# A change to a kernel

A Trainium2 kernel in raw Bass. Each change is traced through the code before it is run; then its result is given, and at the end why.

## The inputs

From the reference program:

~~~python
kernel_name = 'mk_gnn_preln_d1_gnn_r8_358d78'
_drawn_inputs = setup_inputs
def setup_inputs(seed: int=0):
    np.random.seed(seed)
    _w = jnp.asarray
    def _rec_inputs():
        import jax
        import jax.numpy as jnp
        _gk = jax.random.key(seed)
        x = -4.129e-05 + 1 * jax.random.normal(jax.random.fold_in(_gk, 1), (6250, 128), jnp.float32)
        src = jax.random.randint(jax.random.fold_in(_gk, 2), (200000,), 0, 6250, jnp.int32)
        dst = jax.random.randint(jax.random.fold_in(_gk, 3), (200000,), 0, 6250, jnp.int32)
        _o = jnp.argsort(dst, stable=True)
        src = src[_o]
        dst = dst[_o]
        edge_type_16 = jax.random.randint(jax.random.fold_in(_gk, 12), (200000,), 0, 16, jnp.int32)
        return (x, src, dst, edge_type_16)
    x, src, dst, edge_type_16 = _rec_inputs()
    def _L0_gnn_setup():
        import jax, jax.numpy as jnp
        import numpy as np
        N_NODES = 6250
        N_REL = 16
        EMB = 128
        N_BASES = 16
        N_EDGES = 125000
        key = jax.random.key(seed)
        ks = jax.random.split(key, 9)
        src = jax.random.randint(ks[0], (N_EDGES,), 0, N_NODES)
        rel = jax.random.randint(ks[1], (N_EDGES,), 0, N_REL)
        dst = jax.random.randint(ks[2], (N_EDGES,), 0, N_NODES)
        embeddings = jax.random.normal(ks[3], (N_NODES, EMB), dtype=jnp.float32)
        tokeys = jax.random.normal(ks[4], (EMB, EMB), dtype=jnp.float32) / np.sqrt(EMB)
        toqueries = jax.random.normal(ks[5], (EMB, EMB), dtype=jnp.float32) / np.sqrt(EMB)
        relations = jax.random.normal(ks[6], (N_REL, EMB), dtype=jnp.float32)
        comps = jax.random.normal(ks[7], (N_REL, N_BASES), dtype=jnp.float32) / np.sqrt(N_BASES)
        bases_w = jax.random.normal(ks[8], (N_BASES, EMB, EMB), dtype=jnp.float32) / np.sqrt(EMB)
        return {'src': src, 'rel': rel, 'dst': dst, 'embeddings': embeddings, 'tokeys': tokeys, 'toqueries': toqueries, 'relations': relations, 'comps': comps, 'bases_w': bases_w}
    _L0_gnn_all = _L0_gnn_setup()
    _L0_gnn_in = {k: v for k, v in _L0_gnn_all.items() if k in ('tokeys', 'toqueries', 'relations', 'comps', 'bases_w')}
    del _L0_gnn_all
    return {'x': x, 'src': src, 'dst': dst, 'edge_type_16': edge_type_16, 'L0_gnn_tokeys': _L0_gnn_in['tokeys'], 'L0_gnn_toqueries': _L0_gnn_in['toqueries'], 'L0_gnn_relations': _L0_gnn_in['relations'], 'L0_gnn_comps': _L0_gnn_in['comps'], 'L0_gnn_bases_w': _L0_gnn_in['bases_w']}
def setup_inputs(seed=0):
    import zlib
    import numpy as np
    out = dict(_drawn_inputs(seed))
    spreads = {}
    factors = {}
    for name, (base, spread) in spreads.items():
        noise = np.random.default_rng([zlib.crc32(name.encode()), seed]).standard_normal(out[name].shape)
        drawn = base * np.exp(spread * noise) if base else spread * noise
        out[name] = jnp.asarray(drawn.astype(out[name].dtype))
    for name, factor in factors.items():
        out[name] = (out[name] * factor).astype(out[name].dtype)
    return out
~~~

## The kernel

This version passes the check below. Parts that the changes do not touch are left out, as marked.

~~~python
from contextlib import ExitStack
import concourse.bass as bass
from concourse import mybir
from concourse.alu_op_type import AluOpType as ALU
ACT = mybir.ActivationFunctionType
AX = mybir.AxisListType
F32 = mybir.dt.float32
F16 = mybir.dt.float16
BF16 = mybir.dt.bfloat16
I32 = mybir.dt.int32
P = 128
EMB = 128
EPS = 1e-5
def program(nc, x, src, dst, rel, tokeys, toqueries, relations, comps, bases_w, out):
    N = x.shape[0]
    E = src.shape[0]
    R = relations.shape[0]
    NBASE = comps.shape[1]
    assert R == 16 and NBASE == 16 and x.shape[1] == EMB
    NB = -(-N // P)
    LASTN = N - (NB - 1) * P
    EP = 125
    NCOL = E // EP
    TC = 32
    NCH = NCOL // TC
    assert E == EP * NCOL and NCOL == NCH * TC
    WIN = 128
    G = 36
    BCAP = G * P
    STRIDE = 2 * BCAP
    FLOOR = 32
    NREC = NB * STRIDE
    BIG = 2048.0
    SENT = N << 11
    ZROWS = N * R + 1
    Z = nc.dram_tensor("Z_messages", (ZROWS, EMB), F32, kind="Internal").ap()
    stream = nc.dram_tensor("bucket_streams", (NREC // P, P), F32, kind="Internal").ap()
    with ExitStack() as ctx:
        def sb(name, shape, dt):
            return ctx.enter_context(nc.sbuf_tensor(name, shape, dt))
        def sem(name):
            return ctx.enter_context(nc.semaphore(name))
        bank = [ctx.enter_context(nc.psum_tensor(f"bank{i}", [P, 512], F32)) for i in range(8)]
        arena = sb("arena", [P, 3 * G * EMB], F32)
        Q = P // NBASE
        bases = arena[:, 0:EMB * EMB // Q].rearrange("p (h j) -> p h j", j=EMB)
        Gbuf = [arena[:, p * G * EMB:(p + 1) * G * EMB].rearrange("p (k i) -> p k i", k=G) for p in range(2)]
        OW = arena[:, 2 * G * EMB:3 * G * EMB].rearrange("p (k n) -> p k n", k=G)
        marks = arena[0:NB, 2 * G * EMB:3 * G * EMB]
        stage = sb("stage", [P, 8192], F32)
        raw = [stage[0:EP, k * NCOL:(k + 1) * NCOL].bitcast(I32) for k in range(5)]
        ZS = [stage[:, p * 2048:(p + 1) * 2048] for p in range(2)]
        OHS = [stage[0:EP, 4096 + p * 2048:4096 + (p + 1) * 2048].bitcast(F16)
               .rearrange("p (s t) -> p s t", s=WIN) for p in range(2)]
        OHN = [stage[:, p * G * 64:(p + 1) * G * 64].bitcast(BF16).rearrange("p (k n) -> p k n", k=G) for p in range(2)]
        HALF = NB * R // 2
        GCH = -(-NB * EMB // 512)
        gen_nloc = stage[0:EP, 0:NCOL]
        gen_rel = stage[0:EP, NCOL:2 * NCOL]
        gen_cnt = stage[:, 4 * NCOL:4 * NCOL + NB * R]
        gen_cnt_half = [gen_cnt[:, k * HALF:(k + 1) * HALF] for k in range(2)]
        gen_w = stage[:, 4 * NCOL + NB * R:4 * NCOL + 2 * NB * R]
        gen_acc = arena[:, 0:NB * EMB]
        gen_msg_flat = arena[0:EP, NB * EMB:2 * NB * EMB]
        gen_msg = gen_msg_flat.rearrange("p (b i) -> p b i", i=EMB)
        gen_picked = gen_msg_flat[:, 0:NB * R]
        gen_br_flat = arena[0:EP, 2 * NB * EMB:2 * NB * EMB + NB * R]
        gen_br = gen_br_flat.rearrange("p (b r) -> p b r", r=R)
        X = sb("X", [P, NB, EMB], F32)
# ... lines 70 to 87 left out
        OHB = [sb(f"OHB{p}", [EP, NB, TC], F16) for p in range(2)]
        SC = [sb(f"SC{p}", [EP, NB, TC], F16) for p in range(2)]
        PFS = sb("PFS", [EP, NB, TC], F16)
        M = sb("M", [EP, NB, TC], F16)
        COUNT = [sb(f"COUNT{p}", [NB, 1], F32) for p in range(2)]
        RK16 = sb("RK16", [EP, TC], F16)
        pay_all = sb("pay_all", [P, 2, TC * 2 * NB], F16)
        PAY = [pay_all[0:EP, p, :].rearrange("p (x b t) -> p x b t", t=TC, x=2) for p in range(2)]
        late = pay_all[:, :, :].rearrange("p a b -> p (a b)")
        ORT = late[:, 0:G // 2 * P].bitcast(BF16).rearrange("p (k e) -> p k e", e=P)
        BD = late[:, G // 2 * P:G // 2 * P + 2 * P].bitcast(BF16).rearrange("p (t n) -> p t n", t=2)
        own8 = late[:, G // 2 * P + 2 * P:G // 2 * P + 2 * P + 16 * P].bitcast(F32).rearrange("p (t n) -> p t n", t=8)
        DS = [sb(f"DS{p}", [P, 2 * NB], F32) for p in range(2)]
        REC = [sb(f"REC{p}", [NB, WIN], F32) for p in range(2)]
        POS = sb("POS", [NB, NCH + 1], F32)
        LIM = sb("LIM", [NB, 1], F32)
        POSI = sb("POSI", [NB, 1], I32)
        MX = sb("MX", [NB, 1], F32)
        IDXW = [sb(f"IDXW{p}", [NB, 1], I32) for p in range(2)]
        wload = sb("wload", [P, 2, EMB], F32)
        rload = sb("rload", [R, EMB + NBASE], F32)
        KQT = sb("KQT", [P, 2, EMB], F32)
# ... lines 110 to 112 left out
        QI = sb("QI", [P, 2], I32)
# ... lines 114 to 116 left out
        WT = sb("WT", [P, R, EMB], F32)
        H = sb("H", [P, EMB], F32)
        HT = [sb(f"HT{p}", [P, P], F32) for p in range(2)]
        SO = sb("SO", [P, 2 * P], F32)
        PR = [sb(f"PR{p}", [P, P], F32) for p in range(2)]
        V = sb("V", [P, NB, R], F32)
        zrow = sb("zrow", [1, EMB], F32)
        NT = sb("NT", [NB, 6], F32)
        NTI = sb("NTI", [NB, 2], I32)
        ROWI = sb("ROWI", [1, 3 * NB + 1], I32)
        upto16 = sb("upto16", [NB, NB], F32)
        PARI = sb("PARI", [NB, 2], I32)
        RL = [sb(f"RL{p}", [G, P], F32) for p in range(2)]
        RI = sb("RI", [P, G], I32)
        IDX = [sb(f"IDX{p}", [P, G], I32) for p in range(2)]
        NLI = sb("NLI", [P, 2, G], I32)
        NLF = sb("NLF", [P, G], BF16)
        INV = sb("INV", [P, G], F32)
        RRF = sb("RRF", [P, G], BF16)
        OHR = [sb(f"OHR{p}", [P, G, R], BF16) for p in range(2)]
        WC = sb("WC", [P, 6, P], F32)
        W3 = sb("W3", [P, 2, P], BF16)
        CX = sb("CX", [P, P], F32)
        VR = sb("VR", [P, 8, R], F32)
        ORD = sb("ORD", [P, G, 4, R], BF16)
        RS = sb("RS", [P, 8, R], F32)
# ... lines 143 to 145 left out
        O = [sb(f"O{p}", [P, EMB], F32) for p in range(2)]
# ... lines 147 to 153 left out
        names = """const x_in w_in bases_in edges_in kq_t kq_sb wt_mm wt_sb comps_d edge edges_done
            stat varr stdd ln ohb scan pf pfread ncount own m_sum ohs idxw mx pos pay d_mm d_sb rec_mm rec_sb scat
            h th ht so_mm so_sb prod z_mm z_sb zst0 zst1 zrow v nt nt_mm nt_row marks_sb marks_st
            rl0 rl1 rl_t ri dec nlf idx inv rrf ohn ohr ord vr cnt cm cx cs masks x3 w w3 bd tp oht lk ow gat0 gat1 acc o ost0 ost1
            pool_go pe_go iota_p
            g_edges g_prep g_mask g_cnt_mm g_counted g_idx g_rows g_turn_mm g_turned g_lk g_own g_msg
            g_sum_mm g_added g_out g_stored""".split()
        s = {n: sem("s_" + n) for n in names}
        zst = [s["zst0"], s["zst1"]]
        rl = [s["rl0"], s["rl1"]]
        gat = [s["gat0"], s["gat1"]]
        ost = [s["ost0"], s["ost1"]]
        def over_t(ap, n):
            return ap.unsqueeze(2).broadcast_to([ap.shape[0], ap.shape[1], n])
        def over_b(ap, n):
            return ap.unsqueeze(1).broadcast_to([ap.shape[0], n, ap.shape[1]])
        PIECES = [(48, 49, 2, 128), (0, 16, 1, 0), (16, 32, 7, 0), (32, 48, 0, 0)]
        NCOUNT = bank[2][0:NB, 192:193]
        iotaP = bank[4][:, 0:P]
        CNT = bank[3][:, 64:64 + P]
        VT = bank[3][:, 64 + P:64 + 2 * P]
        TPB = (5, 6, 7)
        LKB = ((0, 1), (6, 7))
        def run_steps(eng, step, last):
            for i in range(4):
                step(i, i % 2)
            with eng.Fori(2, (NB - 1) // 2) as j:
                step(j * 2, 0)
                step(j * 2 + 1, 1)
            for i in range(NB - 1, last + 1):
                step(i, i % 2)
        def dyn(i):
            return not isinstance(i, int)
        block = ctx.enter_context(nc.Block())
        @block.sync
        def _(sp):
# ... lines 190 to 202 left out
            def store_z(i, par, n=P):
                sp.wait_ge(s["z_sb"], i * 4 + 4)
                zr = Z[bass.ds(i * (P * R), n * R), :].rearrange("(p r) i -> p (r i)", r=R)
                sp.dma_start(zr, ZS[par][0:n, :]).then_inc(zst[par], 16)
            with sp.Fori(0, (NB - 1) // 2) as j:
# ... lines 208 to 211 left out
            sp.wait_ge(s["nt_row"], 1)
            bad = sp.value_load(ROWI[0:1, 3 * NB:3 * NB + 1], min_val=0, max_val=16 * NB)
            with sp.If(bad < 1):
                def bucket(b, par):
                    if dyn(b) or b < NB:
                        if dyn(b) or b >= 2:
                            sp.wait_ge(s["rl_t"], b - 1)
                        sp.dma_start(RL[par][:, :], stream[bass.ds(b * (STRIDE // P), G), :]).then_inc(rl[par], 16)
                    if dyn(b) or b >= 2:
                        store_out(b - 2, par)
                def store_out(b, par, n=P):
                    sp.wait_ge(s["o"], b + 1)
                    sp.dma_start(out[bass.ds(b * P, n), :], O[par][0:n, :]).then_inc(ost[par], 16)
                bucket(0, 0)
                bucket(1, 1)
# ... lines 227 to 245 left out
        def _(pool):
# ... lines 247 to 263 left out
            g.iota(QI[:, 0:1], [[0, 1]], base=0, channel_multiplier=1)
            g.iota(PARI[:, 0:1], [[0, 1]], base=0, channel_multiplier=1)
            g.memset(epsc[:], EPS)
            g.iota(POSI[:], [[0, 1]], base=0, channel_multiplier=STRIDE)
            g.drain().then_inc(s["const"], 1)
            pool.wait_ge(s["const"], 2)
            g.tensor_copy(POS[:, 0:1], POSI[:])
            g.memset(restart[:, :, 0:1], 0.0)
# ... lines 272 to 280 left out
            g.drain().then_inc(s["const"], 1)
            pool.wait_ge(s["const"], 3)
            g.tensor_scalar_add(LIM[:], POS[:, 0:1], float(BCAP)).then_inc(s["const"], 1)
            def scatter(i, par):
                pool.wait_ge(s["rec_sb"], i + 1)
                pool.wait_ge(s["idxw"], i + 1)
                if dyn(i) or i >= 1:
                    pool.wait_ge(s["scat"], i * 16)
                pool.sem_inc(s["pool_go"], 1)
                g.indirect_dma_start(stream, bass.IndirectOffsetOnAxis(IDXW[par][:, 0:1], 1), REC[par][:], None)\
                    .then_inc(s["scat"], 16)
            def key_query(i, par):
                pool.wait_ge(s["so_sb"], i + 1)
                if dyn(i) or i >= 2:
                    pool.wait_ge(s["rec_mm"], i - 1)
                g.tensor_tensor(PR[par][:], SO[:, 0:P], SO[:, P:2 * P], ALU.mult).then_inc(s["prod"], 1)
            def step(i, par):
                if dyn(i) or 1 <= i <= NB:
                    key_query(i - 1, 1 - par)
                if dyn(i) or 2 <= i:
                    scatter(i - 2, par)
            run_steps(pool, step, NCH + 1)
            g.memset(marks, float(SENT)).then_inc(s["marks_sb"], 1)
            pool.wait_ge(s["marks_sb"], 1)
            pool.wait_ge(s["idxw"], NCH + 1)
            pool.wait_ge(s["scat"], NCH * 16)
            g.indirect_dma_start(stream.rearrange("(a k) p -> a (k p)", k=G),
                                 bass.IndirectOffsetOnAxis(IDXW[NCH % 2][:, 0:1], 1), marks, None)\
                .then_inc(s["marks_st"], 16)
            pool.wait_ge(zst[0], 16 * ((NB + 1) // 2))
            pool.wait_ge(zst[1], 16 * (NB // 2))
            pool.wait_ge(s["zrow"], 16)
            pool.wait_ge(s["nt_row"], 1)
            bad = pool.value_load(ROWI[0:1, 3 * NB:3 * NB + 1], min_val=0, max_val=16 * NB)
            with pool.If(bad < 1):
                def gather(b, par):
                    n = pool.value_load(ROWI[0:1, bass.ds(b, 1)], min_val=FLOOR, max_val=G)
                    pool.wait_ge(s["idx"], b + 1)
                    if dyn(b) or b >= 2:
                        pool.wait_ge(s["acc"], b - 1)
                    pool.sem_inc(s["pool_go"], 1)
                    def tile(k):
                        g.indirect_dma_start(Gbuf[par][:, k, :], None, Z, bass.IndirectOffsetOnAxis(IDX[par][:, k:k + 1], 0))\
                            .then_inc(gat[par], 16)
                    def tail(k):
                        with pool.If(n > k):
                            tile(k)
                            if k + 1 < G:
                                tail(k + 1)
                    for k in range(FLOOR):
                        tile(k)
                    tail(FLOOR)
                for p in range(2):
                    g.memset(Gbuf[p], 0.0).then_inc(s["marks_sb"], 1)
                pool.wait_ge(s["marks_sb"], 3)
                gather(0, 0)
                gather(1, 1)
                with pool.Fori(1, (NB - 1) // 2) as j:
                    gather(j * 2, 0)
                    gather(j * 2 + 1, 1)
                gather(NB - 1, 0)
            with pool.If(bad > 0):
                with pool.Fori(0, NCOL) as t:
                    pool.wait_ge(s["g_idx"], t + 1)
                    pool.sem_inc(s["pool_go"], 1)
                    g.indirect_dma_start(gen_rows, None, Z, bass.IndirectOffsetOnAxis(gen_idx, 0))\
                        .then_inc(s["g_rows"], 16)
        @block.vector
        def _(dve):
            v = nc.vector
            cnt = {}
            def chain(ins, name):
                cnt[name] = cnt.get(name, 0) + 1
                ins.then_inc(s[name], 1)
                dve.wait_ge(s[name], cnt[name])
            dve.wait_ge(s["edges_in"], 48)
            SRC, DST, REL, A, B = raw
            chain(v.tensor_scalar(A, SRC, 7, None, ALU.logical_shift_right), "edge")
            v.tensor_copy(q16[:], A).then_inc(s["edges_done"], 1)
            chain(v.tensor_scalar(B, SRC, 127, None, ALU.bitwise_and), "edge")
            chain(v.tensor_scalar(SRC, DST, 1, None, ALU.logical_shift_right), "edge")
            v.tensor_scalar(hi16[:], SRC, BIG, None, ALU.subtract).then_inc(s["edges_done"], 1)
            dve.wait_ge(s["edges_done"], 2)
            chain(v.tensor_scalar(A, REL, 7, None, ALU.logical_shift_left), "edge")
            chain(v.tensor_tensor(B, A, B, ALU.bitwise_or), "edge")
            chain(v.tensor_scalar(A, DST, 1, 11, ALU.bitwise_and, ALU.logical_shift_left), "edge")
            chain(v.tensor_tensor(B, A, B, ALU.bitwise_or), "edge")
            v.tensor_scalar(lo16[:], B, BIG, None, ALU.subtract).then_inc(s["edges_done"], 1)
            dve.wait_ge(s["edges_done"], 3)
            dve.wait_ge(s["const"], 4)
            chain(v.tensor_scalar(QI[:, 1:2], QI[:, 0:1], Q - 1, None, ALU.bitwise_and), "edge")
            chain(v.tensor_copy(stats[:, 0, 0:1], QI[:, 1:2]), "edge")
            chain(v.tensor_scalar(qmask[:], iotaN[:, 0:Q], stats[:, 0, 0:1], None, ALU.is_equal), "edge")
            dve.wait_ge(s["kq_t"], 3)
            chain(v.tensor_copy(compsB[:], bank[5][:, 128:128 + R]), "edge")
            v.tensor_tensor(compsD[:], over_t(qmask[:], R), over_b(compsB[:], Q), ALU.mult).then_inc(s["comps_d"], 1)
            dve.wait_ge(s["x_in"], 32)
            for b in range(NB):
# ... lines 379 to 391 left out
            def bucket_onehot(i, par):
                if dyn(i) or i >= 2:
                    dve.wait_ge(s["m_sum"], i - 1)
                v.tensor_tensor(OHB[par][:], iotaB[:], over_b(q16[:, bass.ds(i * TC, TC)], NB), ALU.is_equal)\
                    .then_inc(s["ohb"], 1)
                dve.wait_ge(s["ohb"], i + 1)
                if dyn(i) or i >= 2:
                    dve.wait_ge(s["pf"], i * 4 - 4)
                v.tensor_tensor_scan(SC[par][:].rearrange("p b t -> p (b t)"),
                                     restart[:].rearrange("p b t -> p (b t)"),
                                     OHB[par][:].rearrange("p b t -> p (b t)"), 0.0, ALU.mult, ALU.add)\
                    .then_inc(s["scan"], 1)
            def payload(i, par):
                if dyn(i) or i >= 2:
                    dve.wait_ge(s["d_mm"], i - 1)
                for k, half in enumerate((hi16, lo16)):
                    v.tensor_tensor(PAY[par][:, k, :, :], OHB[par][:], over_b(half[:, bass.ds(i * TC, TC)], NB), ALU.mult)\
                        .then_inc(s["pay"], 1)
            def chunk_counts(i, par):
                dve.wait_ge(s["ncount"], i + 1)
                if dyn(i) or i >= 1:
                    dve.wait_ge(s["mx"], i)
                    dve.wait_ge(s["pos"], i)
                v.tensor_tensor(MX[:], COUNT[par][:], MX[:], ALU.max).then_inc(s["mx"], 1)
                v.scalar_tensor_tensor(out=POS[:, bass.ds(i + 1, 1)], in0=COUNT[par][:], scalar=POS[:, bass.ds(i, 1)],
                                       in1=LIM[:], op0=ALU.add, op1=ALU.min).then_inc(s["pos"], 1)
            def ranks(i, par):
                dve.wait_ge(s["pfread"], i * 4 + 4)
                if dyn(i) or i >= 1:
                    dve.wait_ge(s["m_sum"], i)
                v.tensor_tensor(M[:], PFS[:], OHB[par][:], ALU.mult).then_inc(s["own"], 1)
                dve.wait_ge(s["own"], i + 1)
                if dyn(i) or i >= 1:
# ... lines 425 to 429 left out
                    dve.wait_ge(s["d_mm"], i - 1)
                v.tensor_tensor(OHS[par][:], iotaS[:], over_b(RK16[:], WIN), ALU.is_equal).then_inc(s["ohs"], 1)
            def normalise(i):
                if dyn(i) or i >= 1:
                    dve.wait_ge(s["th"], i)
                v.tensor_scalar(H[:], X[:, bass.ds(i, 1), :].rearrange("p a i -> p (a i)"), mv[:, bass.ds(i, 1), 0],
                                rstd[:, bass.ds(i, 1)], ALU.subtract, ALU.mult).then_inc(s["h"], 1)
            def window_index(i, par):
                if dyn(i) or i >= 2:
                    dve.wait_ge(s["scat"], i * 16 - 16)
                v.tensor_copy(IDXW[par][:], POS[:, bass.ds(i, 1)]).then_inc(s["idxw"], 1)
            def step(i, par):
                if dyn(i) or 2 <= i:
                    window_index(i - 2, par)
                if dyn(i) or i < NB:
                    normalise(i)
                if dyn(i) or i < NCH:
                    chunk_counts(i, par)
                if dyn(i) or i + 1 < NCH:
                    bucket_onehot(i + 1, 1 - par)
                if dyn(i) or i < NCH:
                    payload(i, par)
                if dyn(i) or i < NCH:
                    ranks(i, par)
            dve.wait_ge(s["varr"], NB)
            bucket_onehot(0, 0)
            run_steps(dve, step, NCH + 1)
            dve.wait_ge(s["pos"], NCH)
            dve.wait_ge(s["scat"], NCH * 16 - 16)
            v.tensor_copy(IDXW[NCH % 2][:], POS[:, NCH:NCH + 1]).then_inc(s["idxw"], 1)
            dve.wait_ge(s["mx"], NCH)
            chain(v.tensor_tensor(NT[:, 0:1], POS[:, NCH:NCH + 1], POS[:, 0:1], ALU.subtract), "nt")
            chain(v.tensor_scalar(NTI[:, 0:1], NT[:, 0:1], float(P - 1), None, ALU.add), "nt")
            chain(v.tensor_scalar(NTI[:, 1:2], NTI[:, 0:1], 7, None, ALU.logical_shift_right), "nt")
            chain(v.tensor_scalar(NT[:, 1:2], NTI[:, 1:2], float(FLOOR), None, ALU.max), "nt")
            chain(v.tensor_scalar(PARI[:, 1:2], PARI[:, 0:1], 1, None, ALU.bitwise_and), "nt")
            chain(v.tensor_tensor(NT[:, 3:4], NT[:, 1:2], PARI[:, 1:2], ALU.mult), "nt")
            chain(v.tensor_tensor(NT[:, 2:3], NT[:, 1:2], NT[:, 3:4], ALU.subtract), "nt")
            chain(v.tensor_scalar(NT[:, 4:5], MX[:], float(WIN), None, ALU.is_gt), "nt")
            chain(v.tensor_scalar(NT[:, 5:6], NT[:, 0:1], float(BCAP), None, ALU.is_ge), "nt")
            chain(v.tensor_tensor(NT[:, 4:5], NT[:, 4:5], NT[:, 5:6], ALU.max), "nt")
            dve.wait_ge(s["nt_mm"], 1)
            v.tensor_copy(ROWI[:], bank[3][0:1, 0:3 * NB + 1]).then_inc(s["nt_row"], 1)
            dve.wait_ge(s["nt_row"], 1)
            bad = dve.value_load(ROWI[0:1, 3 * NB:3 * NB + 1], min_val=0, max_val=16 * NB)
            with dve.If(bad < 1):
                def records(b):
                    dve.wait_ge(s["rl_t"], b + 1)
                    if dyn(b) or b >= 1:
                        dve.wait_ge(s["dec"], b * 2)
                        dve.wait_ge(s["idx"], b)
                    v.tensor_copy(RI[:], bank[3][:, 0:G]).then_inc(s["ri"], 1)
                def tables(b, par):
                    dve.wait_ge(s["ri"], b + 1)
                    if dyn(b) or b >= 1:
                        dve.wait_ge(s["rrf"], b)
                    v.tensor_scalar(NLI[:, 0, :], RI[:], 127, None, ALU.bitwise_and).then_inc(s["dec"], 1)
                    v.tensor_scalar(NLI[:, 1, :], RI[:], 7, R - 1, ALU.logical_shift_right, ALU.bitwise_and)\
                        .then_inc(s["dec"], 1)
                    v.tensor_scalar(INV[:], RI[:], float(SENT), float(R), ALU.is_ge, ALU.mult).then_inc(s["inv"], 1)
                    dve.wait_ge(s["dec"], b * 2 + 2)
                    dve.wait_ge(s["inv"], b + 1)
                    if dyn(b) or b >= 1:
                        dve.wait_ge(s["ohn"], b)
                        dve.wait_ge(s["ohr"], b)
                    v.tensor_copy(NLF[:], NLI[:, 0, :]).then_inc(s["nlf"], 1)
                    v.tensor_tensor(RRF[:], NLI[:, 1, :], INV[:], ALU.add).then_inc(s["rrf"], 1)
                    dve.wait_ge(s["nlf"], b + 1)
                    dve.wait_ge(s["rrf"], b + 1)
                    if dyn(b) or b >= 2:
                        dve.wait_ge(s["ow"], b * 9 - 9)
                        dve.wait_ge(s["ord"], b - 1)
# ... lines 502 to 505 left out
                def gather_index(b, par):
                    if dyn(b) or b >= 2:
                        dve.wait_ge(s["acc"], b - 1)
                    v.tensor_scalar(IDX[par][:], RI[:], 7, None, ALU.logical_shift_right).then_inc(s["idx"], 1)
                def own_counts(b):
                    dve.wait_ge(s["cnt"], b + 1)
                    if dyn(b) or b >= 1:
                        dve.wait_ge(s["cx"], b)
                    for h in range(2):
                        v.tensor_tensor(own8[:, 4 * h:4 * h + 4, :], bank[h][:, :].rearrange("p (t n) -> p t n", t=4),
                                        over_t(T8[:, 4 * h:4 * h + 4], P), ALU.mult).then_inc(s["cm"], 1)
                    dve.wait_ge(s["cm"], b * 2 + 2)
                    if dyn(b) or b >= 1:
                        dve.wait_ge(s["cs"], b)
                    v.tensor_copy(VR[:], V[:, bass.ds(b, 1), :].broadcast_to([P, 8, R])).then_inc(s["vr"], 1)
                    v.tensor_reduce(CX[:], own8.rearrange("p t n -> p n t"), AX.X, ALU.add).then_inc(s["cx"], 1)
                def weights(b, par):
                    dve.wait_ge(s["cs"], b + 1)
                    base = 10 * b
                    def link(ins, k):
                        ins.then_inc(s["w"], 1)
                        dve.wait_ge(s["w"], base + k)
                    link(v.tensor_scalar(WC[:, 0, :], CNT, 1.0, None, ALU.max), 1)
                    link(v.tensor_tensor(WC[:, 1, :], VT, WC[:, 0, :], ALU.mult), 2)
                    link(v.reciprocal(WC[:, 2, :], WC[:, 1, :]), 3)
                    link(v.tensor_tensor(WC[:, 3, :], VT, WC[:, 2, :], ALU.mult), 4)
                    link(v.tensor_copy(W3[:, 0, :], WC[:, 3, :]), 5)
                    link(v.tensor_tensor(WC[:, 4, :], WC[:, 3, :], W3[:, 0, :], ALU.subtract), 6)
                    link(v.tensor_copy(W3[:, 1, :], WC[:, 4, :]), 7)
                    link(v.tensor_tensor(WC[:, 5, :], WC[:, 4, :], W3[:, 1, :], ALU.subtract), 8)
                    link(v.tensor_scalar(WC[:, 0, :], WC[:, 5, :], X3[:, 2:3], None, ALU.mult), 9)
                    link(v.scalar_tensor_tensor(out=WC[:, 1, :], in0=W3[:, 1, :], scalar=X3[:, 1:2], in1=WC[:, 0, :],
                                                op0=ALU.mult, op1=ALU.add), 10)
                    if dyn(b) or b >= 1:
                        dve.wait_ge(s["lk"], b * 5)
                    for h in range(2):
                        half = slice(64 * h, 64 * h + 64)
                        v.scalar_tensor_tensor(out=BD[half, h, :], in0=W3[half, 0, :], scalar=X3[half, 0:1],
                                               in1=WC[half, 1, :], op0=ALU.mult, op1=ALU.add).then_inc(s["bd"], 1)
                def weighted_onehot(b, par):
                    if dyn(b) or b >= 1:
                        dve.wait_ge(s["acc"], b)
                    for k in range(5):
                        dve.wait_ge(s["lk"], b * 5 + k + 1)
                        for h in range(2 if k < 4 else 1):
                            n = 8 * k + 4 * h
                            v.tensor_tensor(OW[:, n:n + 4, :], OHN[par][:, n:n + 4, :],
                                            bank[LKB[k % 2][h]][:, :].rearrange("p (t n) -> p t n", t=4), ALU.mult)\
                                .then_inc(s["ow"], 1)
                def finish(b, par):
                    dve.wait_ge(s["acc"], b + 1)
                    if dyn(b) or b >= 2:
                        dve.wait_ge(ost[par], out_total(b))
                    v.scalar_tensor_tensor(out=O[par][:], in0=bank[2][:, 0:EMB], scalar=0.0,
                                           in1=X[:, bass.ds(b, 1), :].rearrange("p a i -> p (a i)"), op0=ALU.max, op1=ALU.add)\
                        .then_inc(s["o"], 1)
                def stepb(b, par, o_total):
# ... lines 563 to 599 left out
            with dve.If(bad > 0):
                dve.wait_ge(s["marks_st"], 16)
                dve.wait_ge(s["g_edges"], 48)
                chain(v.tensor_scalar(raw[3], raw[0], P - 1, None, ALU.bitwise_and), "g_prep")
                chain(v.tensor_copy(gen_nloc, raw[3]), "g_prep")
                chain(v.tensor_scalar(raw[4], raw[1], 4, None, ALU.logical_shift_left), "g_prep")
                chain(v.tensor_tensor(raw[3], raw[4], raw[2], ALU.bitwise_or), "g_prep")
                chain(v.tensor_copy(gen_rel, raw[2]), "g_prep")
                chain(v.memset(gen_cnt, 0.0), "g_prep")
                chain(v.memset(gen_acc, 0.0), "g_prep")
                dve.sem_inc(s["g_counted"], 2)
                dve.sem_inc(s["g_added"], 2)
                def masks(t, base):
                    v.tensor_scalar(gen_node, iotaN[0:EP, :], gen_nloc[:, bass.ds(t, 1)], None, ALU.is_equal)\
                        .then_inc(s["g_mask"], 1)
                    v.tensor_tensor(gen_bucket, iotaB[:, :, 0], q16[:, bass.ds(t, 1)].broadcast_to([EP, NB]), ALU.is_equal)\
                        .then_inc(s["g_mask"], 1)
                    v.tensor_scalar(gen_r, iotaN[0:EP, 0:R], gen_rel[:, bass.ds(t, 1)], None, ALU.is_equal)\
                        .then_inc(s["g_mask"], 1)
                    dve.wait_ge(s["g_mask"], base + 3)
                    v.tensor_tensor(gen_br, over_t(gen_bucket, R), over_b(gen_r, NB), ALU.mult).then_inc(s["g_mask"], 1)
                    dve.wait_ge(s["g_mask"], base + 4)
                with dve.Fori(0, NCOL) as t:
# ... lines 623 to 628 left out
                gen_v = V[:].rearrange("p b r -> p (b r)")
                chain(v.tensor_scalar(gen_cnt, gen_cnt, 1.0, None, ALU.max), "g_prep")
                chain(v.tensor_tensor(gen_cnt, gen_cnt, gen_v, ALU.mult), "g_prep")
                chain(v.reciprocal(gen_w, gen_cnt), "g_prep")
                chain(v.tensor_tensor(gen_w, gen_w, gen_v, ALU.mult), "g_prep")
                with dve.Fori(0, NCOL) as t:
                    v.tensor_copy(gen_idx, raw[3][:, bass.ds(t, 1)]).then_inc(s["g_idx"], 1)
                    masks(t, t * 4 + 4 * NCOL)
                    dve.wait_ge(s["g_lk"], t + 1)
                    for k in range(2):
                        v.tensor_tensor(gen_picked[:, k * HALF:(k + 1) * HALF], bank[k][0:EP, 0:HALF],
                                        gen_br_flat[:, k * HALF:(k + 1) * HALF], ALU.mult).then_inc(s["g_own"], 1)
                    dve.wait_ge(s["g_own"], t * 4 + 2)
                    v.tensor_reduce(gen_we, gen_picked, AX.X, ALU.add).then_inc(s["g_own"], 1)
                    dve.wait_ge(s["g_own"], t * 4 + 3)
                    v.tensor_scalar(gen_bw, gen_bucket, gen_we, None, ALU.mult).then_inc(s["g_own"], 1)
                    dve.wait_ge(s["g_own"], t * 4 + 4)
                    dve.wait_ge(s["g_rows"], t * 16 + 16)
                    v.tensor_tensor(gen_msg, over_t(gen_bw, EMB), over_b(gen_rows, NB), ALU.mult).then_inc(s["g_msg"], 1)
                    for k in range(GCH):
                        dve.wait_ge(s["g_sum_mm"], t * GCH + k + 1)
# ... lines 650 to 657 left out
        def _(act):
# ... lines 659 to 668 left out
            def relu_ht(i, par):
                act.wait_ge(s["th"], i + 1)
                if dyn(i) or i >= 2:
                    act.wait_ge(s["z_mm"], i * 4 - 4)
                a.activation(HT[par][:], bank[6][:, 0:P], ACT.Relu).then_inc(s["ht"], 1)
            def copy_prefix(i, par):
                for k, (b0, b1, pb, c0) in enumerate(PIECES):
                    act.wait_ge(s["pf"], i * 4 + k + 1)
                    if k == 0:
                        if dyn(i) or i >= 2:
                            act.wait_ge(s["mx"], i - 1)
                            act.wait_ge(s["pos"], i - 1)
                        a.copy(COUNT[par][:], NCOUNT).then_inc(s["ncount"], 1)
                        if dyn(i) or i >= 1:
                            act.wait_ge(s["own"], i)
                    a.copy(PFS[:, b0:b1, :].rearrange("p b t -> p (b t)"), bank[pb][0:EP, c0:c0 + (b1 - b0) * TC])\
                        .then_inc(s["pfread"], 1)
            def copy_so(i):
                act.wait_ge(s["so_mm"], i + 1)
                if dyn(i) or i >= 1:
                    act.wait_ge(s["prod"], i)
                a.copy(SO[:], bank[6][:, 0:2 * P]).then_inc(s["so_sb"], 1)
            def copy_d(i, par):
                act.wait_ge(s["d_mm"], i + 1)
                if dyn(i) or i >= 2:
                    act.wait_ge(s["rec_mm"], i - 1)
                a.copy(DS[par][:], bank[2][:, 0:2 * NB]).then_inc(s["d_sb"], 1)
            def copy_rec(i, par):
                act.wait_ge(s["rec_mm"], i + 1)
                if dyn(i) or i >= 2:
                    act.wait_ge(s["scat"], i * 16 - 16)
                a.activation(REC[par][:], bank[3][0:NB, 0:WIN], ACT.Copy, bias=BIG * 4097).then_inc(s["rec_sb"], 1)
                if dyn(i) or i < NB:
                    a.activation(V[:, bass.ds(i, 1), :].rearrange("p a r -> p (a r)"), bank[3][:, 256:256 + R],
                                 ACT.Exp, scale=1.0 / EMB).then_inc(s["v"], 1)
                else:
                    a.copy(stats[0:1, 0, 0:1], stats[0:1, 0, 1:2]).then_inc(s["v"], 1)
            def copy_z(i, par):
                for k in range(4):
                    act.wait_ge(s["z_mm"], i * 4 + k + 1)
                    if k == 0 and (dyn(i) or i >= 2):
                        act.wait_ge(zst[par], z_total(i))
                    a.copy(ZS[par][:, k * 512:(k + 1) * 512], bank[4 + k % 2][:, :]).then_inc(s["z_sb"], 1)
# ... lines 712 to 733 left out
            act.wait_ge(s["nt_row"], 1)
            bad = act.value_load(ROWI[0:1, 3 * NB:3 * NB + 1], min_val=0, max_val=16 * NB)
            with act.If(bad < 1):
                def spread_relations(b, par):
                    act.wait_ge(s["ohr"], b + 1)
                    if dyn(b) or b >= 1:
                        act.wait_ge(s["tp"], b)
                    a.copy(ORD[:], OHR[par][:].unsqueeze(2).broadcast_to([P, G, 4, R])).then_inc(s["ord"], 1)
                def bucket(b, par):
                    act.wait_ge(s["tp"], b + 1)
                    if dyn(b) or b >= 1:
                        act.wait_ge(s["lk"], b * 5)
                    for k in range(3):
                        n = min(8, G // 2 - 8 * k)
                        a.copy(ORT[:, 8 * k:8 * k + n, :].rearrange("p k e -> p (k e)"),
                               bank[TPB[k]][:, :].bitcast(BF16)[:, 0:n * P]).then_inc(s["oht"], 1)
                    if dyn(b) or b + 1 < NB:
                        spread_relations(b + 1, 1 - par)
# ... lines 752 to 763 left out
        def _(pe):
# ... lines 765 to 797 left out
            def transpose_h(i):
                pe.wait_ge(s["h"], i + 1)
                if dyn(i) or i >= 1:
                    pe.wait_ge(s["so_sb"], i)
                t_.transpose(bank[6][:, 0:P], H[:], identf[:]).then_inc(s["th"], 1)
# ... lines 803 to 815 left out
            def keys_queries(i, par):
                pe.wait_ge(s["ht"], i + 1)
                t_.matmul(bank[6][:, 0:P], KQT[:, 0, :], HT[par][:], start=True, stop=True)
                t_.matmul(bank[6][:, P:2 * P], KQT[:, 1, :], HT[par][:], start=True, stop=True)\
                    .then_inc(s["so_mm"], 1)
            def messages(i, par):
                for k in range(4):
                    if dyn(i) or i >= 1 or k >= 2:
                        pe.wait_ge(s["z_sb"], i * 4 + k - 1)
                    t_.matmul(bank[4 + k % 2][:, :], HT[par][:], WT[:, 4 * k:4 * k + 4, :].rearrange("p r i -> p (r i)"),
                              start=True, stop=True).then_inc(s["z_mm"], 1)
            def records(i, par):
                pe.wait_ge(s["d_sb"], i + 1)
                if dyn(i) or i >= 1:
                    pe.wait_ge(s["rec_sb"], i)
                    pe.wait_ge(s["v"], i)
                if dyn(i) or i < NB:
                    pe.wait_ge(s["prod"], i + 1)
                    t_.matmul(bank[3][:, 256:256 + R], PR[par][:], relT[:], start=True, stop=True)
                t_.matmul(bank[3][0:NB, 0:WIN], DS[par][:, 0:NB], ident4k[:], start=True, stop=False)
                t_.matmul(bank[3][0:NB, 0:WIN], DS[par][:, NB:2 * NB], identf[:], start=False, stop=True)\
                    .then_inc(s["rec_mm"], 1)
            def step(i, par):
                if dyn(i) or i < NCH:
                    prefix(i, par)
                if dyn(i) or i < NB:
                    transpose_h(i)
                if dyn(i) or 1 <= i <= NCH:
                    compact(i - 1, 1 - par)
                if dyn(i) or i < NB:
                    keys_queries(i, par)
                    messages(i, par)
                if dyn(i) or 2 <= i:
                    records(i - 2, par)
            run_steps(pe, step, NCH + 1)
            pe.wait_ge(s["rec_sb"], NCH)
            pe.wait_ge(s["v"], NCH)
            pe.wait_ge(s["nt"], 10)
            t_.matmul(bank[3][0:1, 0:NB], NT[:, 1:2], identf[0:NB, 0:NB], start=True, stop=True)
            for p in range(2):
                t_.matmul(bank[3][0:1, (1 + p) * NB:(2 + p) * NB], NT[:, 2 + p:3 + p], upto16[:], start=True, stop=True)
            t_.matmul(bank[3][0:1, 3 * NB:3 * NB + 1], NT[:, 4:5], upto16[:, NB - 1:NB], start=True, stop=True)\
                .then_inc(s["nt_mm"], 1)
            pe.wait_ge(s["nt_row"], 1)
            bad = pe.value_load(ROWI[0:1, 3 * NB:3 * NB + 1], min_val=0, max_val=16 * NB)
            with pe.If(bad < 1):
                def turn_records(b, par, rl_total):
                    pe.wait_ge(rl[par], rl_total)
                    if dyn(b) or b >= 1:
                        pe.wait_ge(s["ri"], b)
                    if dyn(b) or b >= 2:
                        pe.wait_ge(s["w"], b * 10 - 10)
                    pe.sem_inc(s["pe_go"], 1)
                    t_.transpose(bank[3][:, 0:G], RL[par][:], identf[0:G, 0:G]).then_inc(s["rl_t"], 1)
                def tables(b, par):
                    pe.wait_ge(s["ohn"], b + 1)
                    pe.wait_ge(s["ohr"], b + 1)
                    if dyn(b) or b >= 1:
                        pe.wait_ge(s["ow"], b * 9)
                    for k in range(9):
                        n = min(8, G - k // 2 * 8)
                        mm = t_.matmul(bank[k % 2][0:n * R, :],
                                       OHR[par][:, k // 2 * 8:k // 2 * 8 + n, :].rearrange("p k r -> p (k r)"),
                                       OHN[par][:, 4 * k:4 * k + 4, :].rearrange("p k n -> p (k n)"),
                                       start=(k < 2), stop=True, skip_group_check=True)
                    mm.then_inc(s["cnt"], 1)
                    if dyn(b) or b >= 1:
                        pe.wait_ge(s["oht"], b * 3)
                    pe.wait_ge(s["ord"], b + 1)
                    for k in range(G // 2):
                        mm = t_.transpose(bank[TPB[k // 8]][:, :].bitcast(BF16)[:, k % 8 * P:(k % 8 + 1) * P],
                                          ORD[:, 2 * k:2 * k + 2, :, :].rearrange("p k x r -> p (k x r)"), identb[:])
                    mm.then_inc(s["tp"], 1)
                def sum_counts(b):
                    pe.wait_ge(s["v"], NCH)
                    pe.wait_ge(s["cx"], b + 1)
                    if dyn(b) or b + 1 < NB:
                        pe.wait_ge(s["ri"], b + 2)
                    pe.wait_ge(s["vr"], b + 1)
                    t_.matmul(VT, VR[:].rearrange("p t r -> p (t r)"), identf[:], start=True, stop=True)
                    t_.matmul(CNT, RS[:].rearrange("p t r -> p (t r)"), CX[:], start=True, stop=True).then_inc(s["cs"], 1)
                def lookups(b):
                    pe.wait_ge(s["oht"], b * 3 + 3)
                    pe.wait_ge(s["bd"], b * 2 + 2)
                    for k in range(5):
                        if k >= 2:
                            pe.wait_ge(s["ow"], b * 9 + 2 * k - 2)
                        for m in range(4 if k < 4 else 2):
                            mm = t_.matmul(bank[LKB[k % 2][m // 2]][:, m % 2 * 2 * P:(m % 2 + 1) * 2 * P], ORT[:, 4 * k + m, :],
                                           BD[:].rearrange("p t n -> p (t n)"), start=(m % 2 == 0), stop=True,
                                           skip_group_check=True)
                        mm.then_inc(s["lk"], 1)
                def aggregate(b, par):
                    g_total = pe.value_load(ROWI[0:1, bass.ds(b + (1 + par) * NB, 1)], min_val=16 * FLOOR, max_val=16 * G * (NB + 1) // 2)
                    pe.wait_ge(s["ow"], b * 9 + 9)
                    pe.wait_ge(gat[par], g_total)
                    if dyn(b) or b >= 1:
                        pe.wait_ge(s["o"], b)
                    for k in range(G):
                        mm = t_.matmul(bank[2][:, 0:EMB], OW[:, k, :], Gbuf[par][:, k, :],
                                       start=(k == 0), stop=(k == G - 1))
                    mm.then_inc(s["acc"], 1)
                def stepb(b, par, rl_total):
                    if dyn(b) or b + 1 < NB:
                        turn_records(b + 1, 1 - par, rl_total)
                    if dyn(b) or b < NB:
                        tables(b, par)
                        sum_counts(b)
                    if dyn(b) or b >= 1:
                        aggregate(b - 1, 1 - par)
                    if dyn(b) or b < NB:
                        lookups(b)
                turn_records(0, 0, 16)
                stepb(0, 0, 16)
                stepb(1, 1, 32)
                with pe.Fori(1, (NB - 1) // 2) as j:
                    stepb(j * 2, 0, j * 16 + 16)
                    stepb(j * 2 + 1, 1, j * 16 + 32)
                stepb(NB - 1, 0, 0)
                stepb(NB, 1, 0)
            with pe.If(bad > 0):
                with pe.Fori(0, NCOL) as t:
                    pe.wait_ge(s["g_mask"], t * 4 + 4)
                    pe.wait_ge(s["g_counted"], t * 2 + 2)
                    for k in range(2):
                        mm = t_.matmul(bank[k][:, 0:HALF], gen_node, gen_br_flat[:, k * HALF:(k + 1) * HALF],
                                       start=True, stop=True)
                    mm.then_inc(s["g_cnt_mm"], 1)
                pe.wait_ge(s["g_counted"], NCOL * 2 + 2)
                with pe.Fori(0, NCOL) as t:
                    pe.wait_ge(s["g_mask"], t * 4 + 4 * NCOL + 4)
# ... lines 947 to 958 left out
_INS = ["x", "src", "dst", "edge_type_16", "L0_gnn_tokeys", "L0_gnn_toqueries", "L0_gnn_relations",
        "L0_gnn_comps", "L0_gnn_bases_w"]
def kernel(**inputs):
# ... lines 962 to 967 left out
    for name in _INS:
        a = _np.ascontiguousarray(inputs[name])
        arrays[f"in_{name}"] = a
        args.append(nc.dram_tensor(f"in_{name}", a.shape, _mybir.dt.from_np(a.dtype), kind="ExternalInput").ap())
    o = nc.dram_tensor("out_0", inputs["x"].shape, _mybir.dt.float32, kind="ExternalOutput").ap()
# ... lines 973 to 976 left out
~~~

## The check

Each version is built for the chip and then run in the instruction-level simulator with its race detector on. The run must end, and the outputs must be finite and agree with the reference within bounds. A version can fail by a data race, a semaphore race, a deadlock, NaN or inf, wrong values, a read of memory that it has not written, or a refusal by the build. The simulator fills memory that was never written with NaN and refuses most reads of bytes that still belong to an earlier tile.

## Change 1, to the kernel above

~~~diff
--- before.py
+++ after.py
@@ -29,6 +29,7 @@
     BCAP = G * P
     STRIDE = 2 * BCAP
     FLOOR = 32
+    FLIGHT = 2
     NREC = NB * STRIDE
     BIG = 2048.0
     SENT = N << 11
@@ -315,11 +316,15 @@
             with pool.If(bad < 1):
                 def gather(b, par):
                     n = pool.value_load(ROWI[0:1, bass.ds(b, 1)], min_val=FLOOR, max_val=G)
+                    done = pool.value_load(ROWI[0:1, bass.ds(b + (1 + par) * NB, 1)], min_val=16 * FLOOR, max_val=16 * G * (NB + 1) // 2)
+                    first = done - n * 16
                     pool.wait_ge(s["idx"], b + 1)
                     if dyn(b) or b >= 2:
                         pool.wait_ge(s["acc"], b - 1)
                     pool.sem_inc(s["pool_go"], 1)
                     def tile(k):
+                        if k >= FLIGHT:
+                            pool.wait_ge(gat[par], first + 16 * (k - FLIGHT + 1))
                         g.indirect_dma_start(Gbuf[par][:, k, :], None, Z, bass.IndirectOffsetOnAxis(IDX[par][:, k:k + 1], 0))\
                             .then_inc(gat[par], 16)
                     def tail(k):
~~~

### Trace

1. The hunks.
 - Hunk 1 adds the constant `FLIGHT = 2`.
 - Hunk 2a adds a second `value_load` in Pool's `gather`, from `ROWI` at column `b + (1 + par) * NB`, and forms `first = done - n * 16`.
 - Hunk 2b makes `tile(k)` wait, for k >= 2, on `gat[par]` at `first + 16 * (k - 1)`. The semaphores are `gat0` and `gat1`; the buffers behind them are `Gbuf[par]` and `IDX[par]`.

2. Is `FLIGHT` sound as a constant? `tile` is traced for Python integers k: 0..31 in `for k in range(FLOOR)` and 32..35 in `tail`. The test `k >= FLIGHT` is therefore a build-time test. Only tiles 0 and 1 of each bucket lack a wait.

3. Who writes `ROWI`, and when? DVE copies `bank[3][0:1, 0:3 * NB + 1]` with `.then_inc(s["nt_row"], 1)`. Pool executes `pool.wait_ge(s["nt_row"], 1)` before `bad` is loaded, ahead of `gather`. NB is 49, so the new column runs from 49 to 146, below the 148 columns of `ROWI`. The read is written and ordered.

4. Does `done` mean the total after bucket b? Columns NB.. come from `NT[:, 2 + p]` against `upto16`. Column 2 of NT keeps the counts of even buckets, since the count times the parity bit is subtracted, and column 3 keeps the odd ones. PE's `aggregate` waits `gat[par]` at the same column for bucket b, so it is the inclusive total times 16. The fill of `upto16` is among left-out lines; its use in PE fixes its meaning. For bucket 0 with n = 32, `done` = 512 and `first` = 0. For bucket 2 with n = 33, `done` = 1040 and `first` = 512. For bucket 48 `first` is the sum over the 24 earlier even buckets. The base is correct.

5. Can the new wait starve? At tile k of a bucket, tiles 0..k-1 have been issued, worth `first + 16 * k` when complete. The wait asks for `first + 16 * (k - 1)`. At k = 2 that is first + 16 of 32 issued; at k = 31, first + 480 of 496; at k = 35 in `tail`, first + 544 of 560. All earlier increments were issued by Pool itself, and a DMA waits for nothing further. No deadlock follows. Whether the builder dislikes the bounds of the expression (512 - 576 is negative in the worst case) cannot be read from these lines; the real values are never negative.

6. Which increments can satisfy the wait? At k = 2 in bucket 0, tile 0 and tile 1 are both in flight on `gat[0]`, with no wait between them. The wait for 16 can be met by tile 0's sixteen increments, by tile 1's sixteen, or by a mixture. At k = 3 the wait is 32. Tiles 1 and 2 can be outstanding, and tile 2's increments can stand in for tile 1's. At k = 17 the wait is first + 256 of first + 272 issued, with the same ambiguity. Does Pool's queue order resolve it? The Trainium skill's DMA page says that the sixteen engines finish independently, that nothing orders DMAs across them, and that two DMAs in flight on one semaphore can pass a wait for the first before it has landed. It asks for one semaphore per in-flight slot. So the wait is on an intermediate value that different increments can meet.

7. Did the earlier code contain such a wait on `gat`? PE waits only on `g_total`, the sum of everything issued for that parity so far. Pool cannot start bucket b before `acc` reaches b - 1, that is, after `aggregate` of bucket b - 2. That wait is unambiguous. Another Pool stream, `scatter`, waits `s["scat"], i * 16` before each issue after the first, so one of its DMAs is outstanding at a time. The new wait leaves two outstanding and names a point between them.

8. Does the ambiguity spoil data? Each tile writes its own `Gbuf[par][:, k, :]`, and PE reads only after the full total. `IDX[par]` is rewritten only after `acc`. No data access depends on the intermediate wait, so values stay right; the fault is in the semaphore protocol only.

9. Weighing. `ROWI`, the base value and progress close. The pair in flight on one `gat[par]` with a wait between their totals does not close, and occurs from tile 2 of bucket 0 on. With the race detector on, the forecast is a semaphore race at the first such wait. The lesser chance is that the simulator treats one Pool queue's completions as ordered, in which case the version passes.

Verdict before the run: it fails with a semaphore race (chance of passing: 17 in 100).

### Result

The version failed with a semaphore race.

~~~text
SemaphoreRace: Pool (I-385) waits for semaphore $176 s_gat0 >= 16, which can be met by Pool (I-373) (incremented it to 16) and also by Pool (I-376) (incremented it to 32): on hardware the wait may pass after either.
~~~

## Trying a fix

Step 6 found this: I-373 and I-376 are tiles 0 and 1 of bucket 0, and I-385 is tile 2's wait for 16 on `s_gat0`. A repair must count everything issued; waiting once per pair does so, keeps the bound of two and leaves `aggregate`'s totals untouched.

~~~diff
--- before.py
+++ after.py
@@ -324,6 +324,6 @@
                     pool.sem_inc(s["pool_go"], 1)
                     def tile(k):
-                        if k >= FLIGHT:
-                            pool.wait_ge(gat[par], first + 16 * (k - FLIGHT + 1))
+                        if k >= FLIGHT and k % FLIGHT == 0:
+                            pool.wait_ge(gat[par], first + 16 * k)
                         g.indirect_dma_start(Gbuf[par][:, k, :], None, Z, bass.IndirectOffsetOnAxis(IDX[par][:, k:k + 1], 0))\
                             .then_inc(gat[par], 16)
~~~

At even k exactly k tiles of the bucket are issued, so `first + 16 * k` needs every increment so far, and later ones follow the wait in Pool's order. Tile 2 waits for 32, tile 34 for first + 544, all already issued, so nothing starves. PE's waits keep their totals. The remaining risk is a second complaint about the computed waits inside `Fori` or nested `If`, which the first failure could have hidden; it weighs little. Chance of passing: 90 in 100.

The patched version ran through, but was refused by a rule of the check.

~~~text
negative_wait: it waits on a semaphore against a negative constant, or a register that may be negative, for which a chip waits for ever: leave such a wait out: ['Pool_tmp_1013', 'Pool_tmp_1022', 'Pool_tmp_1031', 'Pool_tmp_1040', 'Pool_tmp_1049', 'Pool_tmp_1058', 'Pool_tmp_1067', 'Pool_tmp_1076', 'Pool_tmp_1085', 'Pool_tmp_1094', 'Pool_tmp_1103', 'Pool_tmp_11
loaded_wait: it waits on a semaphore against a value that is loaded from memory and that nothing bounds; a chip waits for ever on a negative one: load it with value_load(min_val=, max_val=), which asserts them, or wait against max(value, 0): ['Pool_tmp_1013', 'Pool_tmp_1022', 'Pool_tmp_1031', 'Pool_tmp_1040', 'Pool_tmp_1049', 'Pool_tmp_1058', 'Pool_tmp_1067', 'Pool_tmp_1076', 'Pool_tmp_1085', 'Pool_tmp_1094', 'Pool_tmp_1103', 'Pool_tmp_11
~~~

### A second try, on top of the first

The run shows the semaphore race gone and another fault, which it hid, now refused. The printed lists, cut off, name temporary Pool registers whose waits may be negative and are loaded unbounded. They fit `first = done - n * 16` plus `16 * k`: with `min_val=16 * FLOOR` = 512 and `max_val=G` = 36, the difference may reach 512 - 576 = -64, and step 5 left that open. A repair needs a base never formed by subtraction. Bucket b's base is the inclusive same-parity total through b - 2, already held in `ROWI` at column `b + (1 + par) * NB - 2`; buckets 0 and 1 start at zero. Loading it with PE's bounds gives at least 512, and only additions follow. Dropping the base or loosening bounds would break the count or the rule.

~~~diff
--- before.py
+++ after.py
@@ -317,6 +317,7 @@
                 def gather(b, par):
                     n = pool.value_load(ROWI[0:1, bass.ds(b, 1)], min_val=FLOOR, max_val=G)
-                    done = pool.value_load(ROWI[0:1, bass.ds(b + (1 + par) * NB, 1)], min_val=16 * FLOOR, max_val=16 * G * (NB + 1) // 2)
-                    first = done - n * 16
+                    first = 0
+                    if dyn(b) or b >= 2:
+                        first = pool.value_load(ROWI[0:1, bass.ds(b + ((1 + par) * NB - 2), 1)], min_val=16 * FLOOR, max_val=16 * G * (NB + 1) // 2)
                     pool.wait_ge(s["idx"], b + 1)
                     if dyn(b) or b >= 2:
~~~

Buckets 0 and 1 now wait on constants from 32 up. From bucket 2 on the loaded base is at least 512, and even buckets read from column 49, odd ones from column 99, inside the 148 of `ROWI`. For bucket 2 the base is 512 when bucket 0 had 32 tiles, as before, so each wait still names everything issued. The risk is that the rule does not carry a bound through the added constant; PE waits on its loaded total directly. Chance of passing: 84 in 100.

The patched version passed the check.

The run confirms the wait once per pair and the bounded base; not run on a chip. The first try is what removes the race. If `upto16` is what PE's use of it implies, the second try leaves every wait at the same value and only gives the check a bound that it can follow. Within a bucket each pair drains before the next issues, giving up the overlap across pairs. "keeps the bound of two" holds only within a bucket: the first two tiles of the next bucket go out on the other semaphore with no wait for the last pair of this one, so four can be in flight there. "must count everything issued" is too strict: a semaphore for each in-flight slot would also remove the race. The base rests on `upto16`, filled in left-out lines. "loaded unbounded" is false: both loads carry bounds, but the rule found none on the result. "needs a base never formed by subtraction" is false too: the message also allows `max(value, 0)`.

## Why change 1 failed

The Trainium skill's page on DMA supplies the rule: the sixteen engines finish independently, so a later DMA's completions can fill an earlier one's count. Before the change Pool had no wait on `gat` at all, and PE's stood at the full total, which only the whole set of issued gathers can reach.

By the printed code only the checker objects: no data use hangs on the intermediate wait, since PE still waits for the full `g_total` before reading `Gbuf`. On a chip the throttle would merely be looser (not run).

The second fault has its own rule: a chip waits for ever on a negative value, so a wait's register must be provably non-negative. `done` and `n` were each bounded on load, but those bounds do not keep their difference at zero or above. The true difference is zero or an earlier total and never negative, so here too the run-time value was sound and only its bound was missing.

The trace in hindsight. The forecast was right, and step 6 decided it. Step 3 has one false number, "runs from 49 to 146": the largest odd bucket in `gather` is 47, giving 47 + 98 = 145, and bucket 48 is even, giving 97. The bound of 148 columns still holds. Step 4 rested on the left-out fill of `upto16`; the message's wait for 16 confirms `first` = 0 in bucket 0 only. The doubt in step 5 about the bounds was well placed: the version was built and ran to its first wait, but with the race gone the check refused the waits as possibly negative, and the patched version forms the base without the subtraction. The doubt in step 9, whether one Pool queue's completions count as ordered, is settled too: they do not. Step 8's finding that values stay right was not run on the failing version.

To carry over. When a throttle is added to a stream of DMAs, compare the awaited value with everything already issued on that semaphore. If it is smaller, look at each increment that the wait does not count. One that is ordered after the increments that the wait counts is safe, and so is one ordered after the wait. One that is ordered after neither can meet the wait in place of a counted one: then wait for everything issued, or give each in-flight slot its own semaphore. Where the value is computed at run time, check also that its bounds keep it from going negative.
